# A change to a kernel

A Trainium2 kernel in Tile for eight cores. Each change is traced through the code before it is run; then its result is given, and at the end why.

## The inputs

From the reference program:

~~~python
kernel_name = 'mk_adaln_d1_jaxref_r4_ba4b26'
~~~

The reference program's inputs, by name, type and shape, before any split over the cores:

~~~text
L0_attn_inputs: bfloat16 [8, 1024, 256]
L0_attn_w_in: bfloat16 [768, 256]
L0_attn_w_out: bfloat16 [256, 256]
L0_attn_b_out: bfloat16 [256]
L0_ffn_W_r: bfloat16 [256, 256]
L0_ffn_W_k: bfloat16 [256, 256]
L0_ffn_W_v: bfloat16 [256, 256]
L0_ffn_mu_r: bfloat16 [256]
L0_ffn_mu_k: bfloat16 [256]
L0_c: bfloat16 [8, 256]
L0_wmod: bfloat16 [256, 1536]
~~~

## The kernel

This version passes the check below.

~~~python
import concourse.bass as bass
import concourse.tile as tile
from concourse import mybir
from concourse.libnrt import ArmIdentity, get_dma_mask_from_physical, logical_to_physical_core_id
BF = mybir.dt.bfloat16
F32 = mybir.dt.float32
ALU = mybir.AluOpType
ACT = mybir.ActivationFunctionType
AX = ("core_a", "core_b", "hbm")
NB = 8
H, HD = 16, 16
EPS = 1e-5
def input_shard_spec():
    return {"L0_attn_inputs": (AX, None, None), "L0_c": (AX, None)}
def _target(arm):
    base = arm.logical - arm.logical % 8
    phys = logical_to_physical_core_id(base)
    return phys, ArmIdentity(phys, n=128).pa
def kernel(tc, ins, outs):
    nc = tc.nc
    x_d, w_in_d, w_out_d, b_out_d = (ins[k] for k in ("L0_attn_inputs", "L0_attn_w_in", "L0_attn_w_out", "L0_attn_b_out"))
    wr_d, wk_d, wv_d = ins["L0_ffn_W_r"], ins["L0_ffn_W_k"], ins["L0_ffn_W_v"]
    mur_d, muk_d, c_d, wmod_d = ins["L0_ffn_mu_r"], ins["L0_ffn_mu_k"], ins["L0_c"], ins["L0_wmod"]
    out_d = outs[0]
    RING = 2
    LAG = 4
    import contextlib
    with contextlib.ExitStack() as st:
        cst = st.enter_context(tc.sbuf_pool(name="cst", bufs=1))
        wk = st.enter_context(tc.sbuf_pool(name="wk", bufs=3))
        pp = st.enter_context(tc.sbuf_pool(name="pp", bufs=LAG + 3))
        ps_s = st.enter_context(tc.psum_pool(name="ps_s", bufs=RING))
        ps_a = st.enter_context(tc.psum_pool(name="ps_a", bufs=1))
        ps_m = st.enter_context(tc.psum_pool(name="ps_m", bufs=7 - 2 * RING))
        st.enter_context(tc.manual_schedule())
        xs = cst.tile([128, NB, 256], BF, name="xs")
        xv = x_d[0, :, :].rearrange("(b p) d -> p b d", p=128)
        win = cst.tile([128, 6, 256], BF, name="win")
        wiv = w_in_d[:, :].rearrange("(k p) d -> p k d", p=128)
        wmod = cst.tile([128, 2, 1536], BF, name="wmod")
        wmv = wmod_d[:, :].rearrange("(k p) e -> p k e", p=128)
        ccol = cst.tile([128, 2], BF, name="ccol")
        bcol = cst.tile([128, 2], BF, name="bcol")
        mur = cst.tile([128, 2], BF, name="mur")
        muk = cst.tile([128, 2], BF, name="muk")
        wout = cst.tile([128, 2, 256], BF, name="wout")
        wr = cst.tile([128, 2, 256], BF, name="wr")
        wkk = cst.tile([128, 2, 256], BF, name="wkk")
        wv = cst.tile([128, 2, 256], BF, name="wv")
        nc.sync.dma_start(out=ccol[:], in_=c_d[0, :].rearrange("(k p) -> p k", p=128))
        nc.sync.dma_start(out=xs[:, 0:2, :], in_=xv[:, 0:2, :])
        nc.scalar.dma_start(out=win[:, 0:4, :], in_=wiv[:, 0:4, :])
        nc.sync.dma_start(out=wmod[:, :, 0:512], in_=wmv[:, :, 0:512])
        nc.scalar.dma_start(out=win[:, 4:6, :], in_=wiv[:, 4:6, :])
        nc.sync.dma_start(out=xs[:, 2:4, :], in_=xv[:, 2:4, :])
        nc.sync.dma_start(out=wmod[:, :, 512:1536], in_=wmv[:, :, 512:1536])
        for t, d in ((bcol, b_out_d), (mur, mur_d), (muk, muk_d)):
            nc.sync.dma_start(out=t[:], in_=d[:].rearrange("(k p) -> p k", p=128))
        for t, d in ((wout, w_out_d), (wr, wr_d), (wkk, wk_d), (wv, wv_d)):
            nc.sync.dma_start(out=t[:], in_=d[:, :].rearrange("(k p) d -> p k d", p=128))
        nc.sync.dma_start(out=xs[:, 4:8, :], in_=xv[:, 4:8, :])
        onesb = cst.tile([128, 512], BF, name="onesb")
        nc.vector.memset(onesb[:], 1.0)
        ident = cst.tile([128, 128], BF, name="ident")
        nc.gpsimd.affine_select(out=ident[:], in_=onesb[:, 0:128], compare_op=ALU.is_equal, fill=0.0, base=0,
                                pattern=[[-1, 128]], channel_multiplier=1)
        neghalf = cst.tile([128, 4], F32, name="neghalf")
        nc.gpsimd.memset(neghalf[:], -0.5)
        hm4 = cst.tile([128, 2, 4], F32, name="hm4")
        nc.gpsimd.memset(hm4[:], 0.25)
        nc.gpsimd.affine_select(out=hm4[:], in_=hm4[:], compare_op=ALU.is_ge, fill=0.0, base=0,
                                pattern=[[-16, 2], [-32, 4]], channel_multiplier=1)
        nc.gpsimd.affine_select(out=hm4[:], in_=hm4[:], compare_op=ALU.is_ge, fill=0.0, base=15,
                                pattern=[[16, 2], [32, 4]], channel_multiplier=-1)
        hm = cst.tile([128, 2], F32, name="hm")
        nc.vector.tensor_reduce(out=hm[:], in_=hm4[:], op=ALU.max, axis=mybir.AxisListType.X)
        KT = cst.tile([128, 2, 1024], BF, name="KT")
        QM = cst.tile([128, NB, 2, 2, 128], BF, name="QM")
        V = cst.tile([128, NB, H, HD + 1], BF, name="V")
        h2T = cst.tile([128, 2, 1026], BF, name="h2T")
        xb = cst.tile([128, NB, 256], BF, name="xb")
        y = cst.tile([128, NB, 256], BF, name="y")
        rec = cst.tile([128, NB, H], F32, name="rec")
        recv = cst.tile([128, 8, NB, 256], BF, name="recv")
        wu = ps_s.tile([128, 512], F32, name="wu", tag="S")
        for _ in range(9):
            nc.tensor.matmul(wu[:], lhsT=onesb[:, 0:128], rhs=onesb[:], start=True, stop=True)
        th = cst.tile([128, 2], F32, name="th")
        nc.scalar.activation(out=th[:], in_=ccol[:], func=ACT.Tanh, scale=0.5)
        ch = cst.tile([128, 2], F32, name="ch")
        nc.vector.tensor_scalar(out=ch[:], in0=ccol[:], scalar1=0.5, scalar2=None, op0=ALU.mult)
        silf = cst.tile([128, 2], F32, name="silf")
        nc.vector.scalar_tensor_tensor(out=silf[:], in0=th[:], scalar=1.0, in1=ch[:], op0=ALU.add, op1=ALU.mult)
        sil = cst.tile([128, 2, 2], BF, name="sil")
        nc.vector.tensor_copy(out=sil[:, :, 0], in_=silf[:])
        nc.vector.tensor_tensor(out=sil[:, :, 1], in0=silf[:], in1=sil[:, :, 0], op=ALU.subtract)
        def mod_cols(lo, hi):
            pm = ps_m.tile([128, hi - lo], F32, name="pmod", tag="m")
            for m in range(lo, hi):
                for k in range(2):
                    for s in range(2):
                        nc.tensor.matmul(pm[:, m - lo:m - lo + 1], lhsT=wmod[:, k, m * 128:(m + 1) * 128],
                                         rhs=sil[:, k, s:s + 1], start=(k + s == 0), stop=(k + s == 2))
            return pm
        modT = cst.tile([128, 12], F32, name="modT")
        winT = cst.tile([128, 2, 768], BF, name="winT")
        def ln_stats(src, name):
            st6 = wk.tile([128, 6], F32, name=name + "st", tag=name + "st")
            nc.vector.bn_stats(out=st6[:], in_=src)
            mv = wk.tile([128, 2], F32, name=name + "mv", tag=name + "mv")
            nc.vector.bn_aggr(out=mv[:], in_=st6[:])
            ve = wk.tile([128, 1], F32, name=name + "ve", tag=name + "ve")
            nc.vector.tensor_scalar(out=ve[:], in0=mv[:, 1:2], scalar1=EPS, scalar2=None, op0=ALU.add)
            rs = wk.tile([128, 1], F32, name=name + "rs", tag=name + "rs")
            nc.gpsimd.tensor_tensor(out=rs[:], in0=ve[:], in1=neghalf[:, 0:1], op=ALU.pow)
            return mv, rs
        def ln_apply(src, mv, rs, name):
            xn = wk.tile([128, 256], BF, name=name + "xn", tag=name + "xn")
            nc.vector.tensor_scalar(out=xn[:], in0=src, scalar1=mv[:, 0:1], scalar2=rs[:], op0=ALU.subtract, op1=ALU.mult)
            return xn
        def to_T(xn, dst, sc, bi, name):
            pt = ps_m.tile([128, 2, 128], BF, name=name, tag="m")
            for k in range(2):
                nc.tensor.transpose(pt[:, k, :], xn[:, k * 128:(k + 1) * 128], ident[:])
            for k in range(2):
                nc.vector.tensor_scalar(out=dst(k), in0=pt[:, k, :], scalar1=sc[:, k:k + 1], scalar2=bi[:, k:k + 1],
                                        op0=ALU.mult, op1=ALU.add)
        def prep(i, stats=None):
            if stats is None:
                stats = ln_stats(xs[:, i, :], "l1")
                yield
                yield
            xn = ln_apply(xs[:, i, :], *stats, "l1")
            yield
            hT = wk.tile([128, 2, 128], BF, name="hT", tag="hT")
            to_T(xn, lambda k: hT[:, k, :], modT[:, 2:4], modT[:, 0:2], "phT")
            yield
            pk = ps_m.tile([128, 2, 2, 128], F32, name="pqk", tag="m")
            for s in range(2):
                for g in range(2):
                    for k in range(2):
                        nc.tensor.matmul(pk[:, s, g, :], lhsT=winT[:, k, s * 256 + g * 128:s * 256 + (g + 1) * 128], rhs=hT[:, k, :],
                                         start=(k == 0), stop=(k == 1))
            for e in range(2):
                nc.vector.tensor_scalar(out=QM[:, i, :, e, :], in0=pk[:, 0, :, :], scalar1=hm[:, e:e + 1], scalar2=None, op0=ALU.mult)
            nc.vector.tensor_copy(out=KT[:, :, i * 128:(i + 1) * 128], in_=pk[:, 1, :, :])
            yield
            pv = ps_m.tile([128, 256], F32, name="pv", tag="m")
            for k in range(2):
                nc.tensor.matmul(pv[:], lhsT=hT[:, k, :], rhs=winT[:, k, 512:768], start=(k == 0), stop=(k == 1))
            nc.vector.tensor_copy(out=V[:, i, :, 0:HD], in_=pv[:].rearrange("p (h d) -> p h d", h=H))
            yield
        W = {}
        gates = cst.tile([128, 4], F32, name="gates")
        mus = cst.tile([128, 8], F32, name="mus")
        bbc = cst.tile([128, 256], BF, name="bbc")
        def weights2():
            pm = mod_cols(4, 12)
            nc.vector.tensor_copy(out=modT[:, 4:12], in_=pm[:])
            yield
            nc.vector.tensor_scalar(out=modT[:, 8:10], in0=modT[:, 8:10], scalar1=1.0, scalar2=None, op0=ALU.add)
            sgs, abs_ = [], []
            for o, m, f in ((0, 4, 1.0), (2, 10, 0.5)):
                sg = cst.tile([128, 2], F32, name=f"sg{o}")
                nc.vector.tensor_scalar(out=sg[:], in0=modT[:, m:m + 2], scalar1=0.0, scalar2=2.0 * f, op0=ALU.is_ge, op1=ALU.mult)
                ab = cst.tile([128, 2], F32, name=f"ab{o}")
                nc.vector.tensor_scalar(out=ab[:], in0=modT[:, m:m + 2], scalar1=-1.0, scalar2=0.25, op0=ALU.mult, op1=ALU.max)
                sgs.append(sg), abs_.append(ab)
            for o, m, f in ((0, 4, 1.0), (2, 10, 0.5)):
                nc.vector.tensor_tensor(out=abs_[o // 2][:], in0=modT[:, m:m + 2], in1=abs_[o // 2][:], op=ALU.max)
            for o, m in ((0, mur), (4, muk)):
                nc.vector.tensor_copy(out=mus[:, o:o + 2], in_=m[:])
                nc.vector.tensor_scalar(out=mus[:, o + 2:o + 4], in0=m[:], scalar1=-1.0, scalar2=1.0, op0=ALU.mult, op1=ALU.add)
            for o, m, f in ((0, 4, 1.0), (2, 10, 0.5)):
                nc.vector.scalar_tensor_tensor(out=gates[:, o:o + 2], in0=sgs[o // 2][:], scalar=-f, in1=abs_[o // 2][:], op0=ALU.add, op1=ALU.mult)
            yield
            bg = cst.tile([128, 2], F32, name="bg")
            nc.vector.tensor_tensor(out=bg[:], in0=bcol[:], in1=gates[:, 0:2], op=ALU.mult)
            bls = []
            for k in range(2):
                bl = cst.tile([128, 128], BF, name=f"bl{k}")
                nc.vector.tensor_scalar(out=bl[:], in0=onesb[:, 0:128], scalar1=bg[:, k:k + 1], scalar2=None, op0=ALU.mult)
                bls.append(bl)
            yield
            pb = ps_m.tile([128, 256], F32, name="pb", tag="m")
            for k in range(2):
                nc.tensor.matmul(pb[:, k * 128:(k + 1) * 128], lhsT=bls[k][:], rhs=ident[:], start=True, stop=True)
            nc.vector.tensor_copy(out=bbc[:], in_=pb[:])
            yield
            def tr(src, name):
                pt = ps_m.tile([128, 2, 256], BF, name=name, tag="m")
                for k in range(2):
                    for e in range(2):
                        nc.tensor.transpose(pt[:, k, e * 128:(e + 1) * 128], src[:, e, k * 128:(k + 1) * 128], ident[:])
                return pt
            for src, o, name in ((wout, 0, "woT"), (wv, 2, "wvT")):
                g = cst.tile([128, 2, 256], BF, name=name + "g")
                for e in range(2):
                    nc.vector.tensor_scalar(out=g[:, e, :], in0=src[:, e, :], scalar1=gates[:, o + e:o + e + 1], scalar2=None, op0=ALU.mult)
                yield
                pt = tr(g, name + "p")
                t = cst.tile([128, 2, 256], BF, name=name)
                nc.vector.tensor_copy(out=t[:], in_=pt[:])
                W[name] = t
                yield
            for src, o, name in ((wkk, 4, "wkT"), (wr, 0, "wrT")):
                pt = tr(src, name + "p")
                W[name] = [cst.tile([128, 2, 256], BF, name=f"{name}{s}") for s in range(2)]
                for s in range(2):
                    for k in range(2):
                        nc.vector.tensor_scalar(out=W[name][s][:, k, :], in0=pt[:, k, :], scalar1=mus[:, o + 2 * s + k:o + 2 * s + k + 1], scalar2=None, op0=ALU.mult)
                    if s == 0:
                        yield
                yield
        A = {}
        def normalise(i, acc):
            nc.vector.reciprocal(out=rec[:, i, :], in_=acc[:, :, HD])
            A[i] = cst.tile([128, H, HD], BF, name=f"A{i}")
            nc.vector.tensor_tensor(out=A[i][:], in0=acc[:, :, 0:HD], in1=rec[:, i, :].unsqueeze(2).to_broadcast([128, H, HD]), op=ALU.mult)
        def post(i):
            pt = ps_m.tile([128, 2, 128], BF, name="paT", tag="m")
            Af = A[i][:].rearrange("p h d -> p (h d)")
            for k in range(2):
                nc.tensor.transpose(pt[:, k, :], Af[:, k * 128:(k + 1) * 128], ident[:])
            aT = wk.tile([128, 2, 128], BF, name="aT", tag="aT")
            nc.vector.tensor_copy(out=aT[:], in_=pt[:])
            nc.gpsimd.tensor_tensor(out=xb[:, i, :], in0=xs[:, i, :], in1=bbc[:], op=ALU.add)
            yield
            po = ps_m.tile([128, 256], F32, name="po", tag="m")
            for k in range(2):
                nc.tensor.matmul(po[:], lhsT=aT[:, k, :], rhs=W["woT"][:, k, :], start=(k == 0), stop=(k == 1))
            x1 = wk.tile([128, 256], BF, name="x1", tag="x1")
            nc.vector.tensor_tensor(out=x1[:], in0=po[:], in1=xb[:, i, :], op=ALU.add)
            stats = ln_stats(x1[:], "l2")
            yield
            yield
            xn = ln_apply(x1[:], *stats, "l2")
            yield
            o = 2 + i * 128
            to_T(xn, lambda k: h2T[:, k, o:o + 128], modT[:, 8:10], modT[:, 6:8], "ph2T")
            yield
            pk = ps_m.tile([128, 2, 128], F32, name="pfk", tag="m")
            for d in range(2):
                n = 0
                for s in range(2):
                    for k in range(2):
                        nc.tensor.matmul(pk[:, d, :], lhsT=W["wkT"][s][:, k, d * 128:(d + 1) * 128], rhs=h2T[:, k, o - s:o - s + 128], start=(n == 0), stop=(n == 3))
                        n += 1
            kr = wk.tile([128, 2, 128], BF, name="kr", tag="kr")
            nc.vector.tensor_scalar(out=kr[:], in0=pk[:], scalar1=0.0, scalar2=None, op0=ALU.max)
            k2 = wk.tile([128, 2, 128], BF, name="k2", tag="k2")
            nc.vector.tensor_tensor(out=k2[:], in0=kr[:], in1=kr[:], op=ALU.mult)
            yield
            pr = ps_m.tile([128, 256], F32, name="pfr", tag="m")
            n = 0
            for s in range(2):
                for k in range(2):
                    nc.tensor.matmul(pr[:], lhsT=h2T[:, k, o - s:o - s + 128], rhs=W["wrT"][s][:, k, :], start=(n == 0), stop=(n == 3))
                    n += 1
            t = wk.tile([128, 256], BF, name="t", tag="t")
            nc.scalar.activation(out=t[:], in_=pr[:], func=ACT.Tanh, scale=0.5)
            yield
            pv = ps_m.tile([128, 256], F32, name="pfv", tag="m")
            for d in range(2):
                nc.tensor.matmul(pv[:], lhsT=k2[:, d, :], rhs=W["wvT"][:, d, :], start=(d == 0), stop=(d == 1))
            u = wk.tile([128, 256], BF, name="u", tag="u")
            nc.vector.scalar_tensor_tensor(out=u[:], in0=t[:], scalar=1.0, in1=pv[:], op0=ALU.add, op1=ALU.mult)
            nc.vector.tensor_tensor(out=y[:, i, :], in0=x1[:], in1=u[:], op=ALU.add)
            yield
        ov = out_d[:, :, :].rearrange("r (b p) d -> p r b d", p=128)
        with tc.collective(replica_groups=[list(range(8))], shared_outs=[recv[:]], sems=NB) as cc:
            def send(i):
                for arm in tc.SwitchCoreId([mybir.EngineType.Pool, mybir.EngineType.SP], n=128):
                    phys, pa = _target(arm)
                    r = arm.logical % 8
                    if r:
                        cc.remote_dma(recv[:, r, i, :], y[:, i, :], remote_sem=cc.sems[i], pid=pa.pnc, routing_id=pa.rid,
                                      dma_engine_mask=get_dma_mask_from_physical(int(arm), phys))
                    else:
                        if i == 0:
                            cc.wait_entry_barrier(synchronizes=[recv[:]])
                        tot = 0
                        for q in range(int(arm) // 8 * 8, int(arm) // 8 * 8 + 8):
                            if q != int(arm):
                                tot += bin(get_dma_mask_from_physical(q, int(arm))).count("1")
                        cc.wait_inc(cc.sems[i], tot, acquire=[recv[:, 1:8, i, :]])
                        nc.sync.dma_start(out=ov[:, 0, i, :], in_=y[:, i, :])
                        nc.sync.dma_start(out=ov[:, 1:8, i, :], in_=recv[:, 1:8, i, :])
            units = [(i, j, u) for i in range(NB) for j in [i] + list(range(i)) for u in range(2)]
            N = len(units)
            first_of = {i: min(n for n, x in enumerate(units) if x[0] == i) for i in range(NB)}
            last_of = {i: max(n for n, x in enumerate(units) if x[0] == i) for i in range(NB)}
            acc = {}
            pend = {}
            def scores(ns):
                S = {n: ps_s.tile([128, 2, 2, 2, 128], F32, name="S", tag="S") for n in ns}
                for g in range(2):
                    for n in ns:
                        i, j, u = units[n]
                        for tt in range(2):
                            b = 32 * (2 * u + tt)
                            nc.tensor.matmul(S[n][:, tt, g], lhsT=KT[b:b + 32, g, j * 128:(j + 1) * 128], rhs=QM[b:b + 32, i, g],
                                             start=(g == 0), stop=(g == 1), tile_position=(b, 0), skip_group_check=True)
                for n in ns:
                    i, j, u = units[n]
                    P = pp.tile([128, 2, 2, 2, 128], BF, name="P", tag="P")
                    nc.scalar.activation(out=P[:], in_=S[n][:], func=ACT.Exp)
                    if j == i:
                        nc.gpsimd.affine_select(out=P[:], in_=P[:], compare_op=ALU.is_ge, fill=0.0, base=0,
                                                pattern=[[0, 8], [1, 128]], channel_multiplier=-1)
                    pend[n] = P
            def values(n):
                i, j, u = units[n]
                P = pend.pop(n)
                if n == first_of[i]:
                    acc[i] = ps_a.tile([128, H, HD + 1], F32, name="acc", tag="acc")
                for tt in range(2):
                    for g in range(2):
                        for e in range(2):
                            h = g * 8 + (2 * u + tt) * 2 + e
                            nc.tensor.matmul(acc[i][:, h, :], lhsT=P[:, tt, g, e, :], rhs=V[:, j, h, :],
                                             start=(n == first_of[i] and tt + g + e == 0),
                                             stop=(n == last_of[i] and tt + g + e == 3), skip_group_check=True)
                if n == last_of[i]:
                    normalise(i, acc.pop(i))
            st0 = ln_stats(xs[:, 0, :], "l1")
            st1 = ln_stats(xs[:, 1, :], "l1")
            nc.gpsimd.memset(V[:, :, :, HD:HD + 1], 1.0)
            nc.gpsimd.memset(h2T[:, :, 0:2], 0.0)
            pT = [ps_s.tile([128, 4, 256], BF, name="pwT", tag="S") for k in range(1)]
            for e in range(4):
                for k in range(2):
                    nc.tensor.transpose(pT[0][:, e, k * 128:(k + 1) * 128], win[:, e, k * 128:(k + 1) * 128], ident[:])
            pm = mod_cols(0, 4)
            nc.vector.tensor_copy(out=modT[:, 0:2], in_=pm[:, 0:2])
            nc.vector.tensor_scalar(out=modT[:, 2:4], in0=pm[:, 2:4], scalar1=1.0, scalar2=None, op0=ALU.add)
            nc.scalar.activation(out=winT[:, :, 0:512].rearrange("p k (e f) -> p e k f", e=4),
                                 in_=pT[0][:].rearrange("p e (k f) -> p e k f", k=2), func=ACT.Copy)
            pT2 = ps_s.tile([128, 2, 256], BF, name="pwT2", tag="S")
            for e in range(2):
                for k in range(2):
                    nc.tensor.transpose(pT2[:, e, k * 128:(k + 1) * 128], win[:, 4 + e, k * 128:(k + 1) * 128], ident[:])
            nc.scalar.activation(out=winT[:, :, 512:768].rearrange("p k (e f) -> p e k f", e=2),
                                 in_=pT2[:].rearrange("p e (k f) -> p e k f", k=2), func=ACT.Copy)
            for _ in prep(0, st0):
                pass
            side = [("p1", prep(1, st1))]
            done = set()
            sends = []
            started = {"p1"}
            def step(rate):
                ran = 0
                for name, gen in list(side):
                    if ran >= rate:
                        break
                    try:
                        next(gen)
                        ran += 1
                    except StopIteration:
                        side.remove((name, gen))
                        done.add(name)
                        if name.startswith("o"):
                            sends.append([2, int(name[1:])])
            def drain(name):
                for nm, gen in list(side):
                    if nm == name:
                        for _ in gen:
                            pass
                        side.remove((nm, gen))
                        done.add(nm)
            n = 0
            while n < N + LAG:
                if n < N:
                    i = units[n][0]
                    if i and f"p{i}" not in done:
                        drain(f"p{i}")
                    if n == first_of[i]:
                        if i + 2 < NB:
                            side.append((f"p{i + 2}", prep(i + 2)))
                        if i == 0:
                            side.append(("w", weights2()))
                    if RING == 3:
                        if n % 2 == 0:
                            scores([n, n + 1])
                    else:
                        scores([n])
                step(2)
                if n >= LAG:
                    m = n - LAG
                    values(m)
                    if m == last_of[units[m][0]]:
                        side.append((f"o{units[m][0]}", post(units[m][0])))
                for x in list(sends):
                    x[0] -= 1
                    if x[0] <= 0:
                        send(x[1])
                        sends.remove(x)
                n += 1
            while side or sends:
                step(3)
                for x in list(sends):
                    send(x[1])
                    sends.remove(x)
~~~

## The check

Each version is built for the chip and then run in the instruction-level simulator with its race detector on. The run must end, and the outputs must be finite and agree with the reference within bounds. A version can fail by a data race, a semaphore race, a deadlock, NaN or inf, wrong values, a read of memory that it has not written, or a refusal by the build. The simulator fills memory that was never written with NaN and refuses most reads of bytes that still belong to an earlier tile. Tile gives a tile its slot at its first write; tiles of one tag take their slots in the order in which the code first writes them, while other ready work may be reordered; a deadlock over slots is found when the kernel is built.

## Change 1, to the kernel above

~~~diff
--- before.py
+++ after.py
@@ -22,7 +22,7 @@
     wr_d, wk_d, wv_d = ins["L0_ffn_W_r"], ins["L0_ffn_W_k"], ins["L0_ffn_W_v"]
     mur_d, muk_d, c_d, wmod_d = ins["L0_ffn_mu_r"], ins["L0_ffn_mu_k"], ins["L0_c"], ins["L0_wmod"]
     out_d = outs[0]
-    RING = 2
+    RING = 3
     LAG = 4
     import contextlib
     with contextlib.ExitStack() as st:
~~~

### Trace

1. The diff has one hunk: `RING = 2` becomes `RING = 3`. It touches three things. `ps_s` gets `bufs=RING`, 2 to 3. `ps_m` gets `bufs=7 - 2 * RING`, 3 to 1. The branch `if RING == 3:` now issues `scores([n, n + 1])` on even n in place of `scores([n])`. Tags involved are "S" and "m"; `pp` stays at 7 buffers.

2. PSUM space. An S tile is `[128, 2, 2, 2, 128]` F32, 4096 bytes, two banks; three slots take 6. `acc` is 16*17*4 = 1088 bytes, one bank. The largest "m" tile is `pqk`, 512 fp32 = 2048 bytes, one bank; one slot. The total is 8 banks, which is all of PSUM and fits.

3. The paired scores. N = 2*36 = 72, and u is the innermost index, so n=0,1 are (0,0,0),(0,0,1), n=34,35 share one (i, j), and n=70,71 are the last pair. No index passes 71, and `drain(f"p{i}")` precedes the pair. Does `pp` run short? At even n the pending set is n-4 to n+1, six tiles, before `values(n-4)`; seven slots hold them.

4. The flags in the pair. `start=(g == 0)` is written for both tiles first, then g=1 without start. Each `S[n][:, tt]` is its own 2 KiB bank, fed by one row tile b. The PSUM page of the Trainium skill says a first matmul clears only the bits of its own bank and quadrants, so interleaving two tiles in different banks loses nothing; g=1 lands on clear bits and overwrites. With three S slots, `S[n+1]` needs the slot whose `activation` was issued earlier. This closes.

5. Now "m" with a single slot. Every tile of the tag must be finished with before the next one's first write. In `prep`, `phT`, `pqk` and `pv` are each written and read between two yields. The same holds for `paT`, `po`, `ph2T`, `pfk`, `pfr`, `pfv` and `pb`. Is any "m" tile held across a yield? In `weights2`, `pt = tr(src, name + "p")` for wkT and wrT is read by `tensor_scalar(... in0=pt[:, k, :] ...)` for s=0, then `if s == 0: yield`, then read again for s=1. It is held.

6. Does another generator write an "m" tile in that gap? Each `step(2)` advances the first two entries once. At n=0 side is [p1, p2, w]; n=0 and n=1 advance p1 and p2. At n=2 p1 is drained, p3 is appended; p2 and w run segment 3 and 1. n=3, 4, 5 bring w to segment 4 (`pb`) and p2 to 6. At n=6 p2 is drained and side is [w, p3, o0, p4]: w5 (woT scaling) and p3's stats. n=7: w6 (`woTp`), p3 idle. n=8: w7, p3's `ln_apply`. n=9: w8 (`wvTp`), p3's `to_T`. n=10: w9, which transposes into `wkTp` and reads it for s=0; then p3's segment 5, which writes `pqk`. n=11: w10, the s=1 read of `wkTp`.

7. So the code order is: PE writes `wkTp`; VectorE reads s=0; PE writes `pqk` (needs the only "m" slot); VectorE reads `pqk` into `QM` and `KT`; VectorE reads `wkTp` for s=1. The slot comes free only after the last. VectorE is a strict FIFO by the TensorE page of the Trainium skill, so if emitted in this order its `QM` read waits for PE, PE waits for the slot, and the slot waits for the VectorE instruction behind that read. That is a cycle. With three slots `pqk` simply took another one.

8. Could reordering break it? The s=1 reads are ready early and might be hoisted, but `st.enter_context(tc.manual_schedule())` is in force for the body. Its implementation is not printed; its name points to the written order being kept. That is the remaining doubt.

9. Other places. At n=12 `drain("p3")` is after w10. Then w11 holds `wrTp` while o0's first segment writes `paT`: the same pattern again. The tail `step(3)` runs `post` segments that each finish their own "m" tile. `W["woT"]` is set at n=7, before o0 at n=12, so no missing name.

10. Weighing: space, flags and the P ring close. The single "m" slot held across the yield in `weights2` while `pqk` demands it at n=10 gives a wait cycle, which would be found over slots at build. The forecast is a deadlock; a pass is left only if the s=1 reads are moved ahead.

Verdict before the run: it deadlocks (chance of passing: 8 in 100).

### Result

The version deadlocked.

~~~text
concourse.bass_interp.DeadlockException: Deadlock detected!
Tile pqk_572 (needed by I-573, InstMatmult from kernel.py::142) is waiting for a slot of tag 'm' of pool 'ps_m' (bufs=1); all of that tag's slots are held by wkTp_563.
If the tiles on a line above must be live at the same time, raise bufs= for their tag or give some of them another tag.
Core 0, ins I-574, InstMatmult from kernel.py::142 deadlocked waiting for instruction I-573, InstMatmult from kernel.py::142 to start in instruction I-574
Core 0, ins I-575, InstMatmult from kernel.py::142 deadlocked waiting for instruction I-574, InstMatmult from kernel.py::142 to start in instruction I-575
Core 0, ins I-579, InstMatmult from kernel.py::142 deadlocked waiting for instruction I-578, InstMatmult from kernels/tile_own_c
~~~

## Trying a fix

Steps 5 to 7 found it: wkTp_563 holds the only "m" slot across `if s == 0: yield`, and pqk_572, needed by matmul I-573, waits for it. Reading both halves before yielding frees the slot, for `wrTp` too, and keeps `RING = 3`; PSUM has no spare bank.

~~~diff
--- before.py
+++ after.py
@@ -210,6 +210,4 @@
                     for k in range(2):
                         nc.vector.tensor_scalar(out=W[name][s][:, k, :], in0=pt[:, k, :], scalar1=mus[:, o + 2 * s + k:o + 2 * s + k + 1], scalar2=None, op0=ALU.mult)
-                    if s == 0:
-                        yield
                 yield
         A = {}
~~~

Every "m" tile is now written and last read inside one segment, so its slot is free before the next first write. `weights2` has ten segments instead of twelve and ends its work at n=11; o0 starts at n=12, after all of `W` is set. PSUM stays at 8 banks, P at six of seven slots. At most three generators are part-way, which `wk` holds. A fault hidden behind the deadlock in the paired scores remains a small risk. Chance of passing: 91 in 100.

The patched version passed the check.

The run confirms that the patch cures the fault for the check with `RING = 3` and the paired scores kept; the patched version was not run on a chip. It adds no wait; it gives up two yield points, so each s=1 scaling follows its s=0 scaling directly. The removed line served both `wkTp` and `wrTp`, and no other generator holds an "m" tile across a yield. The two cases were not tested apart.

## Why change 1 failed

The rule that decides the case comes from the message: a tile's first write waits while every slot of its tag is held by a tile not yet released. With one slot and the written order kept, a tile read again after a `yield` blocks whatever another generator first writes to that tag in the gap. Here the wait closes into a cycle, because the s=1 read that would free the slot stands on VectorE behind the reads of `pqk`, which need the blocked matmuls. Before the change `bufs=7 - 2 * RING` gave three slots, and the later tile took another one.

On a chip. The build stops while the instructions are being ordered, so no program exists and nothing reaches a chip.

The trace in hindsight. Steps 5 to 7 decided it, and they hold. A recount of the generator trips, the eight banks and the six pending P tiles agrees.

Step 8 rested on a guess from the name `manual_schedule`; the deadlock supports that the written order was kept. Step 9's second case, `wrTp` held while `paT` is written at n=12, was not reached by the failing version, which stopped at the first cycle; the patched version removes the yield in both.

To carry over. When a change cuts the slots of a shared tag under a fixed schedule, list each tile read again after a `yield`, count what other generators first write to that tag in the gap, and compare the tiles live at once with the slots that are left.
